# Transformer layer: attention and a three-layer MLP with 8-bit weights

A Trainium2 kernel in raw Bass, and a series of changes to it. Each change is traced through the code, then its result is given.

The kernel walks the tokens in blocks of 512 columns on hand-scheduled queues, and cross-engine order comes from counted semaphore waits. For each block PE projects queries and keys into PSUM, the Scalar and Vector engines split each result into two fp16 halves in `piece`, and SP stores the halves to DRAM, counted by `piece_out`. For attention, `sp_stage` loads the halves of four heads at a time into `k_st` and `q_st`, alternating two slot pairs and the semaphores `staged[0]` and `staged[1]` by group parity. `pe_scores` multiplies the staged rows, the Scalar engine writes exponentials into `prob`, and `pe_values` accumulates the weighted values, with `qk_sem`, `exp_sem` and `pv_sem` linking the stages. A conditional block recomputes attention with row maxima when a range test on the query and key norms asks for it.

## The inputs

The reference program's inputs, by name, type and shape:

~~~text
L0_attn_x: float32 [2, 2048, 256]
L0_attn_wq: float32 [16, 256, 16]
L0_attn_bq: float32 [16, 1, 16]
L0_attn_wk: float32 [16, 256, 16]
L0_attn_bk: float32 [16, 1, 16]
L0_attn_wv: float32 [16, 256, 16]
L0_attn_bv: float32 [16, 1, 16]
L0_attn_wo: float32 [256, 256]
L0_attn_bo: float32 [256]
L0_ffn_k0: bool [512, 1024]
L0_ffn_k1: bool [1024, 1024]
L0_ffn_k2: bool [1024, 256]
L0_ffn_s0: float32 []
L0_ffn_s1: float32 []
L0_ffn_s2: float32 []
~~~

## The kernel

This version passes the check below. Parts that the changes do not touch are left out, as marked.

~~~python
import math
from contextlib import ExitStack
from dataclasses import dataclass, replace
import concourse.bass as bass
from concourse import mybir
F32 = mybir.dt.float32
F16 = mybir.dt.float16
BF16 = mybir.dt.bfloat16
U8 = mybir.dt.uint8
I32 = mybir.dt.int32
ACT = mybir.ActivationFunctionType
ALU = mybir.AluOpType
AX = mybir.AxisListType
P = 128
BANK = 512
EPS = 1e-5
@dataclass
class Step:
    kind: str
    u: int = 0
    m: int = 0
    on_act: bool = True
# ... lines 23 to 33 left out
    def last(self):
        return self.hi == self.n
FILLS = {
# ... lines 37 to 49 left out
    def __init__(self):
        self.mm = self.act = self.dve = self.turn = 0
        self.held = [(0, 0)] * 8
    def lay(self, s, ring):
        n, _, helped, alone = FILLS[s.kind]
        s.lo, s.hi, s.n = 0, n, n
        s.bank = ring[self.turn % len(ring)]
        self.turn += 1
        s.free_act, s.free_dve = self.held[s.bank]
        add_act, add_dve = helped if s.on_act else alone
        self.mm, self.act, self.dve = self.mm + 1, self.act + add_act, self.dve + add_dve
        s.mm, s.act, s.dve, s.hi_dve = self.mm, self.act, self.dve, self.dve - 1
        self.held[s.bank] = (self.act if add_act else 0, self.dve if add_dve else 0)
def build(nc, x, wq, bq, wk, bk, wv, bv, wo_t, bo, k0, k1, k2, s0, s1, s2, out):
# ... lines 64 to 80 left out
    SAFE_SCORE = 60.0
    score_scale = float(hd) ** -0.5
    SAFE_NORMS = 0.98 * SAFE_SCORE * 2.0 / score_scale
    QK_SCALE = 1024.0
    RING = 4
    PROB_SLOTS = 8
    GROUP = 4
# ... lines 88 to 91 left out
    WHOLE = [0, 1, 2, 3, 5, 6, 7]
    SHARED = [5, 6, 7]
    O_BANK = 4
    def projections(u):
        return [Step("qk", u, n) for n in range(2 * kd)] + [Step("v", u, m) for m in range(2)]
    def squares(u, pair):
        return [Step("sq", u, 2 * pair), Step("sq", u, 2 * pair + 1)]
    def norm_turn(kind, u):
        return [Step("norm", u, kind), Step("xn", u, kind)]
    def turns(kind, u):
        return [Step(kind, u, k) for k in range(kd)]
    def from_attention(u):
        return ([Step("fetch", u, half) for half in range(kd)],
                [Step("heads", u, c) for c in range(kd * tpb)], [Step("out", u, m) for m in range(2)])
# ... lines 106 to 157 left out
    def lay(s, ring, on_act):
        s.on_act = on_act
        if s.kind in FILLS:
            numbers.lay(s, ring)
        find[s.kind, s.u, s.m] = s
        work.append(s)
# ... lines 164 to 166 left out
    PAIRS = {"l1": (4, 4), "l2": (5, 3), "qk": (1, 1), "v": (2, 2), "out": (2, 2)}
    PART = 10.5
    def lay_idle(n):
        while side and side[0].kind not in FILLS:
            s = side[0]
            if s.kind == "fetch" and n <= group_steps * (block_groups * (s.u - blocks) + 2 * (s.m + 1)):
                break
            lay(side.pop(0), SHARED, False)
# ... lines 175 to 205 left out
    def singles():
        total = 0
        for s in side:
            if s.kind in PAIRS or s.kind == "fetch":
                break
            if s.kind in FILLS:
                matmuls, cost, _, _ = FILLS[s.kind]
                total += cost * (matmuls - s.hi)
        return total
# ... lines 215 to 268 left out
    def block_of(u):
        return u % blocks
# ... lines 271 to 286 left out
    def stores_until(u):
        return 32 * sum(stores.get(v, 0) for v in range(u % RING, u + 1, RING))
    with ExitStack() as ctx:
        def sb(name, shape, dt):
            return ctx.enter_context(nc.sbuf_tensor(name, shape, dt))
        def sem(name):
            return ctx.enter_context(nc.semaphore(name))
        pe, dve, act, pool, sp = nc.tensor, nc.vector, nc.scalar, nc.gpsimd, nc.sync
        psum = ctx.enter_context(nc.psum_tensor("psum", [P, 8, BANK], F32))
        x_sb = sb("x_sb", [P, RING, tpb, dim], F32)
        v_sb = sb("v_sb", [P, tokens // P, heads, va], F32)
        w0 = sb("w0", [P, kd, hidden], F16)
        w1 = sb("w1", [P, kh, hidden], F16)
        w2 = sb("w2", [P, kh, dim], F16)
        wq_sb = sb("wq_sb", [P, kd, dim], F32)
        wk_sb = sb("wk_sb", [P, kd, dim], F32)
        wv_sb = sb("wv_sb", [P, kd, dim], F32)
        wo_sb = sb("wo_sb", [P, kd, dim], F32)
        bq_sb = sb("bq_sb", [P, kd], F32)
        bk_sb = sb("bk_sb", [P, kd], F32)
        bv_sb = sb("bv_sb", [P, dim], F32)
        bo_sb = sb("bo_sb", [P, dim], F32)
        h0_hi = sb("h0_hi", [P, kh, BANK], F16)
        h0_lo = sb("h0_lo", [P, kh, BANK], F16)
        h1_hi = sb("h1_hi", [P, kh, BANK], F16)
        h1_lo = sb("h1_lo", [P, kh, BANK], F16)
        prob = sb("prob", [P, PROB_SLOTS, 2, BANK], F32)
        q_st = sb("q_st", [P, 4, BANK], F16)
        k_st = sb("k_st", [P, 4, seq], F16)
        xn = sb("xn", [P, 2, tpb, dim], F32)
        xt_hi = sb("xt_hi", [P, kd, BANK], F16)
        xt_lo = sb("xt_lo", [P, kd, BANK], F16)
        at = sb("at", [P, kd, BANK], F32)
        piece = sb("piece", [P, 2 * kd, 2, BANK], F16)
        square = sb("square", [P, 2, BANK], BF16)
        att_t = sb("att_t", [P, kd, BANK], F32)
# ... lines 323 to 331 left out
        rstd = sb("rstd", [P, 2, tpb], F32)
        norms = sb("norms", [P, 2, kd, blocks], F32)
        peak = sb("peak", [P, 2, kd], F32)
        flag_f = sb("flag_f", [P, 4], F32)
        flag = sb("flag", [1, 1], I32)
        table = sb("table", [1, 2], F32)
        raw_words = prob[:, :, :, :].rearrange("p s h c -> p (s h c)")
        n0, n1, n2 = 2 * kd * hidden // 4, kh * hidden // 4, kh * dim // 4
        assert n0 + n1 + n2 <= PROB_SLOTS * 2 * BANK
        k0_raw = raw_words[:, 0:n0].bitcast(U8).rearrange("p (k n) -> p k n", k=2 * kd)
        k1_raw = raw_words[:, n0:n0 + n1].bitcast(U8).rearrange("p (k n) -> p k n", k=kh)
        k2_raw = raw_words[:, n0 + n1:n0 + n1 + n2].bitcast(U8).rearrange("p (k n) -> p k n", k=kh)
        def internal(name, shape, dt):
            return nc.dram_tensor(name, shape, dt, kind="Internal").ap()
        x1_dram = internal("x1_rows", (tokens, dim), F32)
        qk_dram = internal("qk_halves", (2, 2, dim, tokens), F16)
        att_dram = internal("att_rows", (dim, tokens), F32)
        den_dram = internal("den_rows", (heads, tokens), F32)
        max_dram = internal("max_rows", (batches * heads, seq), F32)
        gqk_dram = internal("qk_rows", (2, dim, tokens), F32)
        x_in = [sem(f"x_in{i}") for i in range(RING)]
        x_out = [sem(f"x_out{i}") for i in range(RING)]
        x0_in = [sem(f"x0_in{t}") for t in range(tpb)]
        k0_in = [sem(f"k0_in{k}") for k in range(kd)]
        scal_in, k1_in, k2_in, weights_in = (sem(n) for n in ("scal_in", "k1_in", "k2_in", "weights_in"))
        piece_out = [sem(f"piece_out{n}") for n in range(2 * kd)]
        staged = [sem(f"staged{n}") for n in range(2)]
        o_out = [sem(f"o_out{n}") for n in range(2)]
        att_in = [sem(f"att_in{n}") for n in range(kd)]
        consts, scal_done, table_seed, table_ready = (
            sem(n) for n in ("consts", "scal_done", "table_seed", "table_ready"))
        w0_done, w1_act, w1_dve, w2_done, qk_scaled = (
            sem(n) for n in ("w0_done", "w1_act", "w1_dve", "w2_done", "qk_scaled"))
        mm_done, act_done, dve_done = sem("mm_done"), sem("act_done"), sem("dve_done")
        ln, ln_x, squared, peaked, bo_added, halves = (
            sem(n) for n in ("ln", "ln_x", "squared", "peaked", "bo_added", "halves"))
        qk_sem, exp_sem, pv_sem = sem("qk"), sem("exp"), sem("pv")
        o_copied, den_inv, att_ready = sem("o_copied"), sem("den_inv"), sem("att_ready")
        g_zero, g_in, g_pe, g_max, g_mout, g_mrow, g_exp, g_pv, g_o = (
            sem(n) for n in ("g_zero", "g_in", "g_pe", "g_max", "g_mout", "g_mrow", "g_exp", "g_pv", "g_o"))
        g_out = [sem(f"g_out{n}") for n in range(2)]
        CONSTS = 6
        IDENT = 3
        SCALARS = 10
        WEIGHTS_IN = 16 * 10
        LN_STEPS = 2 * tpb + 14
        STAGE = 16 * 2 * 2 * GROUP
        O_MOVE = 16 * 2 * GROUP
        O_ZEROED = 1
        x_tiles = x.rearrange("b s d -> (b s) d").rearrange("(t p) d -> p t d", p=P)
        x1_tiles = x1_dram.rearrange("(t p) d -> p t d", p=P)
        out_tiles = out.rearrange("b s d -> (b s) d").rearrange("(t p) d -> p t d", p=P)
        out_factor = scal[:, 15:16]
        def wait_hi(engine, s):
            if s.on_act:
                engine.wait_ge(act_done, s.act)
            else:
                engine.wait_ge(dve_done, s.hi_dve)
        def x_loads(u):
            return u // RING + 1 - (u % RING == 0)
        def load_x(u):
            i = block_of(u)
            ts = slice(i * tpb, (i + 1) * tpb)
            sp.dma_start(x_sb[:, u % RING], (x_tiles if u < blocks else x1_tiles)[:, ts, :]).then_inc(x_in[u % RING], 16)
        def act_loads():
            for n, s in enumerate((s0, s1, s2)):
                act.dma_start(scal[:, n:n + 1], s.broadcast_to((P, 1))).then_inc(scal_in, 16)
            for k in range(kd):
                act.dma_start(k0_raw[:, k::kd, :], k0.rearrange("(h k p) n -> p k h n", p=P, k=kd)[:, k]
                              ).then_inc(k0_in[k], 16)
        def sp_loads():
# ... lines 403 to 406 left out
            sp.dma_start(k2_raw, k2.rearrange("(k p) n -> p k n", p=P)).then_inc(k2_in, 16)
            for dst, src in ((wq_sb, wq), (wk_sb, wk), (wv_sb, wv), (wo_sb, wo_t)):
                sp.dma_start(dst[:], src.rearrange("(k p) n -> p k n", p=P)).then_inc(weights_in, 16)
            for dst, src in ((bq_sb, bq), (bk_sb, bk)):
                for k in range(kd):
                    sp.dma_start(dst[:, k:k + 1], src[k * hpt:(k + 1) * hpt].rearrange("h a e -> (h e) a")
                                 ).then_inc(weights_in, 16)
            sp.dma_start(bv_sb[:], bv.rearrange("h a e -> a (h e)").broadcast_to((P, dim))).then_inc(weights_in, 16)
            sp.dma_start(bo_sb[:], bo.rearrange("(a n) -> a n", a=1).broadcast_to((P, dim))).then_inc(weights_in, 16)
            for u in range(2, RING - 1):
                load_x(u)
        def pool_constants():
# ... lines 419 to 421 left out
            pool.affine_select(out=ident[:], in_=ident[:], compare_op=ALU.not_equal, fill=1.0, base=0,
                               pattern=[[-1, P]], channel_multiplier=1).then_inc(consts, 1)
            ho = head_ones[:].rearrange("p (h e) -> p h e", e=hd)
            pool.affine_select(out=ho, in_=ho, compare_op=ALU.is_ge, fill=0.0, base=0,
                               pattern=[[-hd, hpt], [0, hd]], channel_multiplier=1).then_inc(consts, 1)
            pool.wait_ge(consts, 4)
            pool.affine_select(out=ho, in_=ho, compare_op=ALU.is_ge, fill=0.0, base=hd - 1,
                               pattern=[[hd, hpt], [0, hd]], channel_multiplier=-1).then_inc(consts, 1)
            pool.memset(v_sb[:, :, :, hd:va], 1.0).then_inc(consts, 1)
            pool_scalars()
            pool.wait_ge(k2_in, 16)
# ... lines 433 to 455 left out
        def dve_w0(m):
            cols = slice(m * hidden // 2, (m + 1) * hidden // 2)
            for k in range(kd):
                dve.wait_ge(k0_in[k], 16)
                dve.tensor_tensor(w0[:, k, cols], k0_raw[:, k, cols], k0_raw[:, kd + k, cols], ALU.subtract
                                  ).then_inc(w0_done, 1)
        def dve_w1():
            dve.wait_ge(k1_in, 16)
            for k in range(1, kh, 2):
                dve.tensor_scalar(w1[:, k, :], k1_raw[:, k, :], scal[:, 13:14], scal[:, 14:15], ALU.mult, ALU.add
                                  ).then_inc(w1_dve, 1)
        def act_w1():
            act.wait_ge(k1_in, 16)
            act.wait_ge(scal_done, SCALARS)
            for k in range(0, kh, 2):
                act.activation(w1[:, k, :], k1_raw[:, k, :], ACT.Identity, scale=scal[:, 13:14], bias=scal[:, 14:15]
                               ).then_inc(w1_act, 1)
# ... lines 473 to 565 left out
        def out_no(u):
            return u - blocks if u < redo else u - redo_out + blocks
        def ready_after(u, m):
            return 2 * tpb * out_no(u) + tpb + per_bank * (m + 1)
        def pe_pair(s):
# ... lines 571 to 579 left out
            for i in range(s.lo, s.hi):
# ... lines 581 to 597 left out
                for bank, first in ((s, 0), (s.mate, 1)):
# ... lines 599 to 601 left out
                    if s.kind == "l1":
                        w, a = w0[rows, k, cols], (xt_hi, xt_lo)[term][rows, k, :]
                    elif s.kind == "l2":
                        w, a = w1[rows, k, cols], (h0_hi, h0_lo)[term][rows, k, :]
                    elif s.kind == "qk":
                        w, a = (wq_sb, wk_sb)[m % 2][rows, k, m // 2 * P:(m // 2 + 1) * P], at[rows, k, :]
                    else:
                        tile = m * per_bank + part
                        src, wide_w = (at, wv_sb) if s.kind == "v" else (att_t, wo_sb)
                        to = psum[:, bank.bank, part * dim:(part + 1) * dim]
                        w, a = src[rows, k, tile * P:(tile + 1) * P], wide_w[rows, k, :]
                    mm = pe.matmul(to, w, a, start=(turned == 0 and j == 0), stop=(turned == 1 and j == length - 1))
                    if i == 2 * n - 1:
                        mm.then_inc(mm_done, 1)
                    elif not turned and j == length - 1:
                        mm.then_inc(halves, 1)
        def pe_scores(n, tile, pair):
            g, tp = divmod(n, group_steps)
            t = 2 * tp + tile
            e = 4 * n + 2 * tile + pair
            if e >= 2:
                pe.wait_ge(exp_sem, e - 1)
            slot = g % 2 * 2 + pair
            for r in range(2):
                rows = slice(64 * r, 64 * r + 64)
                mm = pe.matmul(psum[:, 2 * pair + r, :], k_st[rows, slot, t * P:(t + 1) * P], q_st[rows, slot, :],
                               start=True, stop=True)
            mm.then_inc(qk_sem, 1)
        def pe_values(n):
            g, tp = divmod(n, group_steps)
            b, g4 = g // (qblocks * block_groups), g % block_groups
            for tile in range(2):
                t = 2 * tp + tile
                if t == 0:
                    pe.wait_ge(o_copied, O_ZEROED + g)
                    pe.wait_ge(dve_done, find["v", (b + 1) * qblocks - 1, 1].dve)
                for j in range(GROUP):
                    e = 4 * n + 2 * tile + j // 2
                    if j % 2 == 0:
                        pe.wait_ge(exp_sem, e + 1)
                    mm = pe.matmul(psum[32 * j:32 * j + va, O_BANK, :], v_sb[:, b * key_tiles + t, GROUP * g4 + j, :],
                                   prob[:, e % PROB_SLOTS, j % 2, :], start=(t == 0), stop=(t == key_tiles - 1))
                mm.then_inc(pv_sem, 1)
        def pe_attention(n):
            if n == 0:
                pe.wait_ge(act_done, scores_free[0])
                pe.wait_ge(dve_done, scores_free[1])
            if n % group_steps == 0:
                g = n // group_steps
                pe.wait_ge(staged[g % 2], STAGE * (g // 2 + 1))
        def act_steps(steps):
            for s in steps:
# ... lines 654 to 659 left out
                    continue
                elif s.kind == "turn_x":
                    act.wait_ge(mm_done, s.mm)
                    act.activation(xt_hi[:, m, :], psum[:, bank, :], ACT.Copy).then_inc(act_done, 1)
                elif s.kind == "turn_at":
                    act.wait_ge(mm_done, s.mm)
                    act.activation(at[:, m, :], psum[:, bank, :], ACT.Copy).then_inc(act_done, 1)
                elif s.kind in ("l1", "l2"):
                    hi = (h0_hi if s.kind == "l1" else h1_hi)[:, m, :]
                    act.wait_ge(mm_done, s.mm)
                    act.activation(hi, psum[:, bank, :], ACT.Relu).then_inc(act_done, 1)
                elif s.kind == "qk":
                    act.wait_ge(qk_scaled, 4)
                    act.wait_ge(mm_done, s.mm)
                    if u:
                        act.wait_ge(piece_out[m], 16 * u)
                    bias = (bq_sb, bk_sb)[m % 2][:, m // 2:m // 2 + 1]
                    act.activation(piece[:, m, 0, :], psum[:, bank, :], ACT.Identity, bias=bias).then_inc(act_done, 1)
                elif s.kind == "gqk":
                    act.wait_ge(mm_done, s.mm)
                    if u > redo:
                        act.wait_ge(piece_out[m], 16 * (blocks + u - redo))
                    else:
                        act.wait_ge(piece_out[m], 16 * blocks)
                    bias = (bq_sb, bk_sb)[m % 2][:, m // 2:m // 2 + 1]
                    act.activation(g_piece(m), psum[:, bank, :], ACT.Identity, bias=bias).then_inc(act_done, 1)
        def act_attention(n):
            for tile in range(2):
                for pair in range(2):
                    e = 4 * n + 2 * tile + pair
                    act.wait_ge(qk_sem, e + 1)
                    if e >= PROB_SLOTS:
                        act.wait_ge(pv_sem, (e - PROB_SLOTS) // 2 + 1)
                    act.activation(prob[:, e % PROB_SLOTS], psum[:, 2 * pair:2 * pair + 2, :], ACT.Exp,
                                   scale=score_scale / QK_SCALE ** 2).then_inc(exp_sem, 1)
        def dve_steps(steps):
            for s in steps:
                u, m, bank = s.u, s.m, s.bank
                if s.kind == "o":
# ... lines 699 to 731 left out
                        dve.tensor_scalar(hi[:, m, :], psum[:, bank, :], 0.0, None, ALU.max).then_inc(dve_done, 1)
                        dve.wait_ge(dve_done, s.hi_dve)
                    dve.scalar_tensor_tensor(lo[:, m, :], psum[:, bank, :], 0.0, hi[:, m, :], ALU.max, ALU.subtract
                                             ).then_inc(dve_done, 1)
                elif s.kind == "l3":
                    xs = x_sb[:, u % RING, m * per_bank:(m + 1) * per_bank, :].rearrange("p a b -> p (a b)")
                    dve.wait_ge(mm_done, s.mm)
                    dve.scalar_tensor_tensor(xs, psum[:, bank, :], out_factor, xs, ALU.mult, ALU.add).then_inc(dve_done, 1)
                elif s.kind == "qk":
                    bias = (bq_sb, bk_sb)[m % 2][:, m // 2:m // 2 + 1]
                    dve.wait_ge(qk_scaled, 4)
                    if s.on_act:
                        dve.wait_ge(act_done, s.act)
                    else:
                        dve.wait_ge(mm_done, s.mm)
                        dve.wait_ge(piece_out[m], 16 * u)
                        dve.tensor_scalar(piece[:, m, 0, :], psum[:, bank, :], bias, None, ALU.add).then_inc(dve_done, 1)
                        dve.wait_ge(dve_done, s.hi_dve)
                    dve.scalar_tensor_tensor(piece[:, m, 1, :], psum[:, bank, :], bias, piece[:, m, 0, :],
                                             ALU.add, ALU.subtract).then_inc(dve_done, 1)
                elif s.kind == "sq":
                    dve.wait_ge(mm_done, s.mm)
                    dve.reduce_max(norms[:, m % 2, m // 2, u:u + 1], psum[:, bank, :], AX.X).then_inc(dve_done, 1)
                elif s.kind == "v":
                    dve.wait_ge(mm_done, s.mm)
                    for t in range(per_bank):
                        dve.tensor_tensor(v_sb[:, block_of(u) * tpb + m * per_bank + t, :, 0:hd],
                                          psum[:, bank, t * dim:(t + 1) * dim].rearrange("p (h e) -> p h e", e=hd),
                                          bv_sb[:].rearrange("p (h e) -> p h e", e=hd), ALU.add).then_inc(dve_done, 1)
                elif s.kind == "out":
                    xs = x_sb[:, u % RING, m * per_bank:(m + 1) * per_bank, :].rearrange("p a b -> p (a b)")
# ... lines 763 to 808 left out
        def dve_xn(s):
            u, n = s.u, norm_no[s.u, s.m]
            dve.wait_ge(ln, LN_STEPS * (n + 1))
            if n >= 2:
                dve.wait_ge(mm_done, turned[n - 2])
            for t in range(tpb):
                dve.tensor_scalar(xn[:, n % 2, t, :], x_sb[:, u % RING, t, :], moment[:, n % 2, t, 0:1],
                                  rstd[:, n % 2, t:t + 1], ALU.subtract, ALU.mult).then_inc(ln_x, 1)
        def dve_heads(s):
            half, c = divmod(s.m, tpb)
            no = out_no(s.u)
            cols = slice(c * P, (c + 1) * P)
            dve.wait_ge(att_in[half], 16 * 2 * (no + 1))
            dve.reciprocal(den_t[:, half, cols], den_t[:, half, cols]).then_inc(den_inv, 1)
            dve.wait_ge(den_inv, 2 * tpb * no + s.m + 1)
            dve.tensor_tensor(att_t[:, half, cols], att_t[:, half, cols], den_t[:, half, cols], ALU.mult
                              ).then_inc(att_ready, 1)
        def dve_o(g):
            dve.wait_ge(pv_sem, key_tiles * (g + 1))
            if g >= 2:
                dve.wait_ge(o_out[g % 2], O_MOVE * (g // 2))
            dve.tensor_copy(o_sb[:, g % 2, :], psum[:, O_BANK, :]).then_inc(o_copied, 1)
        def dve_peak():
            dve.wait_ge(dve_done, find["sq", blocks - 1, 2 * kd - 1].dve)
            dve.tensor_reduce(peak[:], norms[:], AX.X, ALU.max).then_inc(peaked, 1)
            dve.wait_ge(peaked, 1)
            dve.tensor_tensor(flag_f[:, 0:kd], peak[:, 0, :], peak[:, 1, :], ALU.add).then_inc(peaked, 1)
            dve.wait_ge(peaked, 2)
            dve.reduce_max(flag_f[:, kd:kd + 1], flag_f[:, 0:kd], AX.X).then_inc(peaked, 1)
        def dve_range(s):
            dve.wait_ge(mm_done, s.mm)
            dve.reduce_max(flag_f[0:1, 0:1], psum[0:1, s.bank, 0:P], AX.X).then_inc(dve_done, 1)
            dve.wait_ge(dve_done, s.dve - 2)
            dve.tensor_scalar(flag_f[0:1, 1:2], flag_f[0:1, 0:1], SAFE_NORMS * QK_SCALE ** 2, None, ALU.is_le
                              ).then_inc(dve_done, 1)
            dve.wait_ge(dve_done, s.dve - 1)
            dve.tensor_scalar(flag[:], flag_f[0:1, 1:2], -1.0, 1.0, ALU.mult, ALU.add).then_inc(dve_done, 1)
        def pool_steps(steps):
            for s in steps:
                u, m = s.u, s.m
                if s.kind == "qk" and s.last():
                    wait_hi(pool, s)
                    if 2 * kd * u + m >= 2:
                        v, k = (u, m - 2) if m >= 2 else (u - 1, m + 2)
                        pool.wait_ge(mm_done, find["sq", v, k].mm)
                    pool.tensor_tensor(square[:, m % 2, :], piece[:, m, 0, :], piece[:, m, 0, :], ALU.mult
                                       ).then_inc(squared, 1)
                elif s.kind == "fetch" and m == 0:
                    pool.wait_ge(x_in[u % RING], 16 * x_loads(u))
                    pool.tensor_tensor(x_sb[:, u % RING], x_sb[:, u % RING],
                                       bo_sb[:].unsqueeze(1).broadcast_to((P, tpb, dim)), ALU.add).then_inc(bo_added, 1)
        def sp_steps(steps):
            for s in steps:
# ... lines 862 to 864 left out
                        g = s.u // group_steps
                        if g + 1 < groups:
                            sp_stage(g + 1)
                elif s.kind == "o":
                    sp_o(u)
                elif s.kind == "stage":
                    sp_stage(u)
                elif s.kind == "load":
                    sp_load(u)
                elif s.kind == "fetch":
                    sp_fetch(u, m)
                elif s.kind not in FILLS or not s.last():
                    continue
                elif s.kind == "qk":
                    sp.wait_ge(dve_done, s.dve)
                    dst = qk_dram[m % 2, :, m // 2 * P:(m // 2 + 1) * P, u * BANK:(u + 1) * BANK]
                    sp.dma_start(dst.rearrange("c p t -> p c t"), piece[:, m]).then_inc(piece_out[m], 16)
                elif s.kind == "gqk":
                    i = block_of(u)
                    sp.wait_ge(act_done, s.act)
                    sp.dma_start(gqk_dram[m % 2, m // 2 * P:(m // 2 + 1) * P, i * BANK:(i + 1) * BANK], g_piece(m)
                                 ).then_inc(piece_out[m], 16)
                elif s.kind == "l3":
                    ts = slice(block_of(u) * tpb + m * per_bank, block_of(u) * tpb + (m + 1) * per_bank)
                    sp.wait_ge(dve_done, s.dve)
                    sp.dma_start((x1_tiles if u < blocks else out_tiles)[:, ts, :],
                                 x_sb[:, u % RING, m * per_bank:(m + 1) * per_bank, :]).then_inc(x_out[u % RING], 16)
        def sp_load(u):
            old = u - RING
            if old >= 0:
                if stores_until(old):
                    sp.wait_ge(x_out[old % RING], stores_until(old))
                sp.wait_ge(ln_x, tpb * (last_norm[old] + 1))
            if u >= blocks:
                i = block_of(u)
                sp.wait_ge(x_out[i % RING], stores_until(i))
            load_x(u)
        def sp_stage(g):
            b, g4 = g // (qblocks * block_groups), g % block_groups
            qb = g // block_groups
            if g % (qblocks * block_groups) == 0:
                for n in range(2 * kd):
                    sp.wait_ge(piece_out[n], 16 * qblocks * (b + 1))
            if g >= 2:
                sp.wait_ge(qk_sem, 2 * key_tiles * (g - 1))
            keys = slice(b * seq, (b + 1) * seq)
            queries = slice(qb * BANK, (qb + 1) * BANK)
            for j in range(GROUP):
                slot, row = g % 2 * 2 + j // 2, 64 * (j % 2)
                hrows = slice((GROUP * g4 + j) * hd, (GROUP * g4 + j + 1) * hd)
                for c in range(2):
                    rows = slice(row + 2 * c * hd, row + 2 * (c + 1) * hd)
                    sp.dma_start(k_st[rows, slot, :], qk_dram[1, c:c + 1, hrows, keys].broadcast_to((2, hd, seq))
                                 ).then_inc(staged[g % 2], 16)
                    sp.dma_start(q_st[rows, slot, :], qk_dram[0, :, hrows, queries]).then_inc(staged[g % 2], 16)
        def sp_o(g):
            qb, g4 = divmod(g, block_groups)
            cols = slice(qb * BANK, (qb + 1) * BANK)
            sp.wait_ge(o_copied, O_ZEROED + g + 1)
            for j in range(GROUP):
                h = GROUP * g4 + j
                sp.dma_start(att_dram[h * hd:(h + 1) * hd, cols], o_sb[32 * j:32 * j + hd, g % 2, :]
                             ).then_inc(o_out[g % 2], 16)
                sp.dma_start(den_dram[h:h + 1, cols], o_sb[32 * j + hd:32 * j + va, g % 2, :]).then_inc(o_out[g % 2], 16)
        def sp_fetch(u, half):
            i, no = block_of(u), out_no(u)
            if u < redo:
                g = i * block_groups + 2 * half
                for n in range(2):
                    sp.wait_ge(o_out[n], O_MOVE * (g // 2 + 1))
            else:
                for n in range(2):
                    sp.wait_ge(g_out[n], 16 * heads * qblocks * batches)
            if no:
                before = find["out", u - 1 if u != redo_out else redo - 1, 1]
                sp.wait_ge(mm_done, before.mm)
            cols = slice(i * BANK, (i + 1) * BANK)
            hs = P // hd
            sp.dma_start(att_t[:, half, :], att_dram[half * P:(half + 1) * P, cols]).then_inc(att_in[half], 16)
            sp.dma_start(den_t[:, half, :], den_dram[half * hs:(half + 1) * hs, cols].unsqueeze(1).broadcast_to(
                (hs, hd, BANK))).then_inc(att_in[half], 16)
        g_words = prob[:, :, :, :].rearrange("p s h c -> p (s h c)")
        gp = prob[:, 0:2].rearrange("p s h c -> p (s h) c")
        gq = g_words[0:va, 2 * 2 * BANK:2 * 2 * BANK + seq]
        gk = h0_hi[0:va].rearrange("p k t -> p (k t)").bitcast(F32)
        gmax = g_words[:, 5 * 2 * BANK:5 * 2 * BANK + key_tiles]
        gmrow = g_words[0:key_tiles, 5 * 2 * BANK + BANK:5 * 2 * BANK + BANK + P]
        go = o_sb
        all_heads = [(b, h) for b in range(batches) for h in range(heads)]
        G_IN = 16 * 2
        G_PE = key_tiles + 1 + key_tiles * qblocks
        G_MAX = key_tiles + 1
        def g_piece(m):
            return prob[:, m // 2, m % 2, :]
        def sp_maxima():
            for n, (b, h) in enumerate(all_heads):
                keys, hrows = slice(b * seq, (b + 1) * seq), slice(h * hd, (h + 1) * hd)
                if n == 0:
                    for m in range(2 * kd):
                        sp.wait_ge(piece_out[m], 16 * 2 * blocks)
                    sp.wait_ge(mm_done, done_inputs[0])
                else:
                    sp.wait_ge(g_pe, G_PE * n)
                sp.dma_start(gq[1:va, :], gqk_dram[0, hrows, keys]).then_inc(g_in, 16)
                sp.dma_start(gk[1:va, :], gqk_dram[1, hrows, keys]).then_inc(g_in, 16)
                sp.wait_ge(g_max, G_MAX * (n + 1))
                sp.dma_start(max_dram[n].rearrange("(s p) -> s p", p=P), gmrow).then_inc(g_mout, 16)
                sp.wait_ge(g_mout, 16 * (n + 1))
                sp.dma_start(gq[0:1, :], max_dram[n:n + 1, :]).then_inc(g_mrow, 16)
                for qb in range(qblocks):
                    cols = slice(b * seq + qb * BANK, b * seq + (qb + 1) * BANK)
                    sp.wait_ge(g_o, n * qblocks + qb + 1)
                    sp.dma_start(att_dram[hrows, cols], go[0:hd, qb % 2, :]).then_inc(g_out[qb % 2], 16)
                    sp.dma_start(den_dram[h:h + 1, cols], go[hd:va, qb % 2, :]).then_inc(g_out[qb % 2], 16)
        def pe_maxima():
            for n, (b, h) in enumerate(all_heads):
                pe.wait_ge(g_in, G_IN * (n + 1))
                pe.wait_ge(g_zero, 2 * n + 2)
                if n:
                    pe.wait_ge(g_exp, n * key_tiles * qblocks)
                    pe.wait_ge(g_o, n * qblocks)
                for s in range(key_tiles):
                    if s >= 2:
# ... lines 988 to 995 left out
                pe.wait_ge(g_max, G_MAX * (n + 1))
                for qb in range(qblocks):
                    for t in range(key_tiles):
                        e = (n * qblocks + qb) * key_tiles + t
                        if e >= 2:
                            pe.wait_ge(g_exp, e - 1)
# ... lines 1002 to 1006 left out
        def pe_maxima_values(n, b, h, qb, t):
            e = (n * qblocks + qb) * key_tiles + t
            pe.wait_ge(g_exp, e + 1)
            if t == 0 and n * qblocks + qb >= 2:
                pe.wait_ge(g_o, n * qblocks + qb - 1)
            pe.matmul(psum[0:va, 4 + qb % 2, :], v_sb[:, b * key_tiles + t, h, :], gp[:, e % 4, :],
                      start=(t == 0), stop=(t == key_tiles - 1)).then_inc(g_pv, 1)
        def act_maxima():
            for n in range(len(all_heads)):
                for qb in range(qblocks):
                    for t in range(key_tiles):
                        e = (n * qblocks + qb) * key_tiles + t
                        act.wait_ge(g_pe, G_PE * n + key_tiles + 1 + qb * key_tiles + t + 1)
                        if e >= 4:
                            act.wait_ge(g_pv, e - 3)
                        act.activation(gp[:, e % 4, :], psum[:, t % 2, :], ACT.Exp,
                                       scale=score_scale / QK_SCALE ** 2).then_inc(g_exp, 1)
        def dve_maxima():
            for n in range(len(all_heads)):
                if n:
                    dve.wait_ge(g_pe, G_PE * n)
                else:
                    dve.wait_ge(mm_done, done_inputs[0])
                    for m in range(2 * kd):
                        dve.wait_ge(piece_out[m], 16 * 2 * blocks)
                dve.memset(gq[0:1, :], 0.0).then_inc(g_zero, 1)
                dve.memset(gk[0:1, :], 1.0).then_inc(g_zero, 1)
                for s in range(key_tiles):
                    dve.wait_ge(g_pe, G_PE * n + s + 1)
                    dve.tensor_reduce(gmax[:, s:s + 1], psum[:, 4 * (s % 2):4 * (s % 2) + 4, :], AX.XY, ALU.max,
                                      negate=True).then_inc(g_max, 1)
                dve.wait_ge(g_pe, G_PE * n + key_tiles + 1)
                dve.tensor_copy(gmrow, psum[0:key_tiles, 0, 0:P]).then_inc(g_max, 1)
                for qb in range(qblocks):
                    o = n * qblocks + qb
                    dve.wait_ge(g_pv, (o + 1) * key_tiles)
                    if o >= 2:
                        dve.wait_ge(g_out[qb % 2], 16 * 2 * (o // 2))
                    dve.tensor_copy(go[0:va, qb % 2, :], psum[0:va, 4 + qb % 2, :]).then_inc(g_o, 1)
        sp_loads()
# ... lines 1047 to 1070 left out
        with nc.If(out_of_range > 0):
# ... lines 1072 to 1088 left out
            outputs = work[again_b:]
            pe.wait_ge(g_o, len(all_heads) * qblocks)
            pe_steps(outputs)
            act_steps(outputs)
# ... lines 1093 to 1098 left out
def kernel(**inputs):
# ... lines 1100 to 1102 left out
    def features_first(w):
        return np.ascontiguousarray(np.asarray(w).transpose(1, 0, 2)).reshape(w.shape[1], -1)
    a = {n.removeprefix("L0_"): np.asarray(v) for n, v in inputs.items()}
    arrays = {
# ... lines 1107 to 1116 left out
    args = [nc.dram_tensor(n, v.shape, mybir.dt.from_np(v.dtype), kind="ExternalInput").ap()
            for n, v in arrays.items()]
    shape = a["attn_x"].shape
    result = nc.dram_tensor("out_y", shape, F32, kind="ExternalOutput").ap()
# ... lines 1121 to 1124 left out
~~~

## The check

Each version is built for the chip and then run in the instruction-level simulator with its race detector on. The run must end, and the outputs must be finite and agree with the reference within bounds. A version can fail by a data race (a PSUM bank conflict among them), a semaphore race, a deadlock, NaN or inf, wrong values, a read of memory that it has not written, or a refusal by the build. The simulator fills memory that was never written with NaN and refuses most reads of bytes that still belong to an earlier tile.

## Change 1, to the kernel above

~~~diff
--- before.py
+++ after.py
@@ -344,7 +344,8 @@
         def internal(name, shape, dt):
             return nc.dram_tensor(name, shape, dt, kind="Internal").ap()
         x1_dram = internal("x1_rows", (tokens, dim), F32)
-        qk_dram = internal("qk_halves", (2, 2, dim, tokens), F16)
+        q_dram = internal("q_halves", (dim, 2, 2, tokens), F16)
+        k_dram = internal("k_halves", (dim, 2, tokens), F16)
         att_dram = internal("att_rows", (dim, tokens), F32)
         den_dram = internal("den_rows", (heads, tokens), F32)
         max_dram = internal("max_rows", (batches * heads, seq), F32)
@@ -375,13 +376,15 @@
         SCALARS = 10
         WEIGHTS_IN = 16 * 10
         LN_STEPS = 2 * tpb + 14
-        STAGE = 16 * 2 * 2 * GROUP
+        STAGE = 16 * 2 * 2
         O_MOVE = 16 * 2 * GROUP
         O_ZEROED = 1
         x_tiles = x.rearrange("b s d -> (b s) d").rearrange("(t p) d -> p t d", p=P)
         x1_tiles = x1_dram.rearrange("(t p) d -> p t d", p=P)
         out_tiles = out.rearrange("b s d -> (b s) d").rearrange("(t p) d -> p t d", p=P)
         out_factor = scal[:, 15:16]
+        def pieces_out(m, n):
+            return 16 * n * (2 - m % 2)
         def wait_hi(engine, s):
             if s.on_act:
                 engine.wait_ge(act_done, s.act)
@@ -672,15 +675,15 @@
                     act.wait_ge(qk_scaled, 4)
                     act.wait_ge(mm_done, s.mm)
                     if u:
-                        act.wait_ge(piece_out[m], 16 * u)
+                        act.wait_ge(piece_out[m], pieces_out(m, u))
                     bias = (bq_sb, bk_sb)[m % 2][:, m // 2:m // 2 + 1]
                     act.activation(piece[:, m, 0, :], psum[:, bank, :], ACT.Identity, bias=bias).then_inc(act_done, 1)
                 elif s.kind == "gqk":
                     act.wait_ge(mm_done, s.mm)
                     if u > redo:
-                        act.wait_ge(piece_out[m], 16 * (blocks + u - redo))
+                        act.wait_ge(piece_out[m], pieces_out(m, blocks) + 16 * (u - redo))
                     else:
-                        act.wait_ge(piece_out[m], 16 * blocks)
+                        act.wait_ge(piece_out[m], pieces_out(m, blocks))
                     bias = (bq_sb, bk_sb)[m % 2][:, m // 2:m // 2 + 1]
                     act.activation(g_piece(m), psum[:, bank, :], ACT.Identity, bias=bias).then_inc(act_done, 1)
         def act_attention(n):
@@ -744,7 +747,7 @@
                         dve.wait_ge(act_done, s.act)
                     else:
                         dve.wait_ge(mm_done, s.mm)
-                        dve.wait_ge(piece_out[m], 16 * u)
+                        dve.wait_ge(piece_out[m], pieces_out(m, u))
                         dve.tensor_scalar(piece[:, m, 0, :], psum[:, bank, :], bias, None, ALU.add).then_inc(dve_done, 1)
                         dve.wait_ge(dve_done, s.hi_dve)
                     dve.scalar_tensor_tensor(piece[:, m, 1, :], psum[:, bank, :], bias, piece[:, m, 0, :],
@@ -877,8 +880,12 @@
                     continue
                 elif s.kind == "qk":
                     sp.wait_ge(dve_done, s.dve)
-                    dst = qk_dram[m % 2, :, m // 2 * P:(m // 2 + 1) * P, u * BANK:(u + 1) * BANK]
-                    sp.dma_start(dst.rearrange("c p t -> p c t"), piece[:, m]).then_inc(piece_out[m], 16)
+                    dims, columns = slice(m // 2 * P, (m // 2 + 1) * P), slice(u * BANK, (u + 1) * BANK)
+                    if m % 2:
+                        sp.dma_start(k_dram[dims, :, columns], piece[:, m]).then_inc(piece_out[m], 16)
+                    else:
+                        for half in range(2):
+                            sp.dma_start(q_dram[dims, half, :, columns], piece[:, m]).then_inc(piece_out[m], 16)
                 elif s.kind == "gqk":
                     i = block_of(u)
                     sp.wait_ge(act_done, s.act)
@@ -904,19 +911,19 @@
             qb = g // block_groups
             if g % (qblocks * block_groups) == 0:
                 for n in range(2 * kd):
-                    sp.wait_ge(piece_out[n], 16 * qblocks * (b + 1))
+                    sp.wait_ge(piece_out[n], pieces_out(n, qblocks * (b + 1)))
             if g >= 2:
                 sp.wait_ge(qk_sem, 2 * key_tiles * (g - 1))
             keys = slice(b * seq, (b + 1) * seq)
             queries = slice(qb * BANK, (qb + 1) * BANK)
-            for j in range(GROUP):
-                slot, row = g % 2 * 2 + j // 2, 64 * (j % 2)
-                hrows = slice((GROUP * g4 + j) * hd, (GROUP * g4 + j + 1) * hd)
-                for c in range(2):
-                    rows = slice(row + 2 * c * hd, row + 2 * (c + 1) * hd)
-                    sp.dma_start(k_st[rows, slot, :], qk_dram[1, c:c + 1, hrows, keys].broadcast_to((2, hd, seq))
-                                 ).then_inc(staged[g % 2], 16)
-                    sp.dma_start(q_st[rows, slot, :], qk_dram[0, :, hrows, queries]).then_inc(staged[g % 2], 16)
+            for pair in range(2):
+                slot, h = g % 2 * 2 + pair, GROUP * g4 + 2 * pair
+                dims = slice(h * hd, (h + 2) * hd)
+                k_rows = k_dram[dims, :, keys].rearrange("d c t -> (d c) t")
+                sp.dma_start(k_st[:, slot, :], k_rows.unsqueeze(1).broadcast_to((4 * hd, 2, seq))
+                             ).then_inc(staged[g % 2], 16)
+                sp.dma_start(q_st[:, slot, :], q_dram[dims, :, :, queries].rearrange("d k c t -> (d k c) t")
+                             ).then_inc(staged[g % 2], 16)
         def sp_o(g):
             qb, g4 = divmod(g, block_groups)
             cols = slice(qb * BANK, (qb + 1) * BANK)
@@ -961,7 +968,7 @@
                 keys, hrows = slice(b * seq, (b + 1) * seq), slice(h * hd, (h + 1) * hd)
                 if n == 0:
                     for m in range(2 * kd):
-                        sp.wait_ge(piece_out[m], 16 * 2 * blocks)
+                        sp.wait_ge(piece_out[m], pieces_out(m, blocks) + 16 * blocks)
                     sp.wait_ge(mm_done, done_inputs[0])
                 else:
                     sp.wait_ge(g_pe, G_PE * n)
@@ -1028,7 +1035,7 @@
                 else:
                     dve.wait_ge(mm_done, done_inputs[0])
                     for m in range(2 * kd):
-                        dve.wait_ge(piece_out[m], 16 * 2 * blocks)
+                        dve.wait_ge(piece_out[m], pieces_out(m, blocks) + 16 * blocks)
                 dve.memset(gq[0:1, :], 0.0).then_inc(g_zero, 1)
                 dve.memset(gk[0:1, :], 1.0).then_inc(g_zero, 1)
                 for s in range(key_tiles):
~~~

The change splits qk_dram into q_dram and k_dram with interleaved halves, writes each q piece twice, and stages each head pair with one DMA into k_st and one into q_st. Two things are to be checked: whether k_st and q_st rows pair every key half with every query half of the same dimension, and whether every piece_out and staged wait counts all DMAs it covers.

In `q_dram` the second axis is a copy: for `half` 0 and 1 SP stores all of `piece[:, m]`. Flattened by `"d k c t -> (d k c) t"`, row 4d + 2a + b of `q_st` holds query half b of dimension d, whatever a is. `k_dram` flattens to rows 2d + a, each repeated by `broadcast_to((4 * hd, 2, seq))`, so row 4d + 2a + b of `k_st` holds key half a of that d. All four half products occur once. The 8 * hd = 128 rows put head `h` in rows 0-63 and `h + 1` in 64-127, the two slices `pe_scores` uses.

An even m now issues two stores of 16 per block, an odd m one; `16 * n * (2 - m % 2)` gives 32n and 16n. The gqk stores stay single, hence `+ 16 * blocks`. A refill of `piece`, and each gqk write of `g_piece(m)`, waits for the full count, so no later store counts early.

`sp_stage` issues 2 pairs times 2 DMAs, 64 per group, which is `STAGE`. Group g waits for the `qk_sem` count of group g - 2, signalled after PE's own `staged` wait, so thresholds stay unambiguous.

Verdict: it passes the check.

Result: the version passed the check.

## Change 2, on top of change 1

~~~diff
--- before.py
+++ after.py
@@ -675,7 +675,7 @@
                     act.wait_ge(qk_scaled, 4)
                     act.wait_ge(mm_done, s.mm)
                     if u:
-                        act.wait_ge(piece_out[m], pieces_out(m, u))
+                        act.wait_ge(piece_out[m], 16 * u)
                     bias = (bq_sb, bk_sb)[m % 2][:, m // 2:m // 2 + 1]
                     act.activation(piece[:, m, 0, :], psum[:, bank, :], ACT.Identity, bias=bias).then_inc(act_done, 1)
                 elif s.kind == "gqk":
~~~

The change makes the Scalar engine's "qk" step wait for 16 * u on piece_out[m] instead of pieces_out(m, u). Two things are to be checked: whether every store of the previous block has finished reading piece[:, m, 0, :] before the activation overwrites it, and whether the Vector write of piece[:, m, 1, :], which on that path waits on act_done, also follows those stores.

For even m the SP "qk" step runs `for half in range(2)` and issues two stores, each with `piece[:, m]` as its source and each adding 16 to `piece_out[m]`. One block therefore adds 32. Block u = 1 refills the same `piece[:, m, 0, :]`, and the Scalar engine's wait on `piece_out[m]` before it now asks for 16 * 1 = 16.

No wait separates the two stores, and by the Trainium skill's page "DMA: Bandwidth & Descriptors" they may finish in either order. With both in flight on one semaphore, increments from the engines of one can even fill the count of the other. At m = 0 the value 16 can thus be met by either store, and the activation overwrites the half that the remaining store may still be reading. Odd m has one store per block, so 16 * u stays exact there.

The Vector write of `piece[:, m, 1, :]` has, on this path, the step's waits `dve.wait_ge(qk_scaled, 4)` and `dve.wait_ge(act_done, s.act)`, neither on `piece_out`. It inherits the short wait, so the second half is exposed too.

Verdict: it fails with a semaphore race.

Result: the version failed with a semaphore race.

~~~text
SemaphoreRace: Activation (I-12868) waits for semaphore $118 piece_out0 >= 16, which can be met by SP (I-18706) (incremented it to 16) and also by SP (I-18707) (incremented it to 32): on hardware the wait may pass after either.
~~~

## Change 3, on top of change 1

~~~diff
--- before.py
+++ after.py
@@ -376,7 +376,7 @@
         SCALARS = 10
         WEIGHTS_IN = 16 * 10
         LN_STEPS = 2 * tpb + 14
-        STAGE = 16 * 2 * 2
+        STAGE = 16 * 2 * 2 * GROUP
         O_MOVE = 16 * 2 * GROUP
         O_ZEROED = 1
         x_tiles = x.rearrange("b s d -> (b s) d").rearrange("(t p) d -> p t d", p=P)
~~~

The change sets STAGE, the amount per group that pe_attention waits for on staged, to 16 * 2 * 2 * GROUP instead of 16 * 2 * 2. Two things are to be checked: whether the DMAs of sp_stage raise staged[g % 2] to the value waited for at each group, and whether sp_stage can issue them without needing a qk_sem count that comes only after that wait.

In the version it starts from, `sp_stage` runs `for pair in range(2)` with one `sp.dma_start` into `k_st` and one into `q_st`. That is 4 DMAs of 16, so a group adds 64 to `staged[g % 2]`. `STAGE` is now 16 * 2 * 2 * 4 = 256. At g = 0 `pe_attention` waits for `staged[0]` to reach 256, while `sp_stage(0)` brings it to 64. Reaching 256 takes four even groups: 0, 2, 4 and 6.

The next to add to `staged[0]` is `sp_stage(2)`, and its `if g >= 2` branch first waits for `qk_sem` to reach 2 * key_tiles * 1. That count is the scores of group 0, raised by `mm.then_inc(qk_sem, 1)` in `pe_scores`, which stands behind the `staged` wait because it reads the staged rows.

The circle closes: PE waits for 256 with 64 present, SP cannot issue group 2 while `qk_sem` is 0, and only PE raises `qk_sem`. The Scalar engine's first exponential into `prob` waits for `qk_sem` at 1 and never starts, and later PE work that the Vector engine needs stays queued.

Verdict: it deadlocks.

Result: the version deadlocked.

~~~text
DeadlockException: Deadlock detected!
simulate(): machine quiescent with 33 timeline(s) still parked — deadlock:
  core 0 I-13010: parked on SemWait { wait: SyncWait { sync_type: semaphore, id: 146, ant_name: Some("qk"), wait_mode: sem_ge_imm, wait_value: Some(1), wait_reg: None }, receive_overhead_ns: 8 }
  core 0 I-13012: parked on DeviceAcquire { device: Engine { engine: Activation, component: WAIT_STAGE }, role: OTHER, parts: DeviceParts { mask: 65535, mode: 0 } }
  core 0 I-13014: parked on DeviceAcquire { device: Engine { engine: Activation, component: WAIT_STAGE }, role: OTHER, parts: DeviceParts { mask: 65535, mode: 0 } }
  core 0 I-13016: parked on DeviceAcquire { device: Engine { engine: Activation, component: WAIT_STAGE }, role: OTHER, parts: DeviceParts { mask: 65535, mode: 0 } }
[cut]
~~~
